# A change to a kernel

A Trainium2 kernel in Tile for eight cores. Each change is traced through the code before it is run; then its result is given, and at the end why.

## The inputs

From the reference program:

~~~python
kernel_name = 'mk_vit_tower_d1_tok_img512_r4_fbbe28'
~~~

The reference program's inputs, by name, type and shape, before any split over the cores:

~~~text
x: bfloat16 [8, 1, 128, 128]
L0_tok_W1_w: bfloat16 [128, 256]
L0_tok_W1_b: bfloat16 [128]
L0_tok_W1_sw: bfloat16 [128, 256]
L0_tok_W1_sb: bfloat16 [128]
L0_tok_W2_w: bfloat16 [128, 256]
L0_tok_W2_b: bfloat16 [128]
L0_tok_W2_sw: bfloat16 [128, 256]
L0_tok_W2_sb: bfloat16 [128]
L0_tok_W3_w: bfloat16 [128, 128]
L0_tok_W3_b: bfloat16 [128]
L0_tok_eps_in1: bfloat16 [256]
L0_tok_eps_out1: bfloat16 [128]
L0_tok_eps_in2: bfloat16 [256]
L0_tok_eps_out2: bfloat16 [128]
L0_attn_Wqkv: bfloat16 [384, 128]
L0_attn_bqkv: bfloat16 [384]
L0_attn_Wproj: bfloat16 [128, 128]
L0_attn_bproj: bfloat16 [128]
L0_ffn_ln_g: bfloat16 [128]
L0_ffn_ln_b: bfloat16 [128]
L0_ffn_wg_group: bfloat16 [128, 4]
L0_ffn_wg_inner: bfloat16 [4, 128, 8]
L0_ffn_W1: bfloat16 [4, 8, 128, 512]
L0_ffn_b1: bfloat16 [4, 8, 512]
L0_ffn_W2: bfloat16 [4, 8, 512, 128]
L0_ffn_b2: bfloat16 [4, 8, 128]
L0_ffn_gln_g: bfloat16 [4, 128]
L0_ffn_gln_b: bfloat16 [4, 128]
~~~

## The kernel

This version passes the check below.

~~~python
import math
import ml_dtypes
import numpy as np
from concourse import bass, mybir
BF = mybir.dt.bfloat16
F32 = mybir.dt.float32
A = mybir.ActivationFunctionType
OP = mybir.AluOpType
AX = mybir.AxisListType
EPS = 1e-5
EPS2 = EPS * EPS / (1 + EPS)
def input_shard_spec():
    g = ("core_a", "core_b")
    return {
        "x": (("core_a", "core_b", "hbm"), None, None, None),
        "L0_ffn_W1": (g, "hbm", None, None),
        "L0_ffn_W2": (g, "hbm", None, None),
        "L0_ffn_b1": (g, "hbm", None),
        "L0_ffn_b2": (g, "hbm", None),
    }
def _hilo(a):
    hi = a.astype(ml_dtypes.bfloat16)
    lo = (a - hi.astype(np.float64)).astype(ml_dtypes.bfloat16)
    return hi, lo
def _split3(v):
    p = []
    for _ in range(3):
        p.append(float(ml_dtypes.bfloat16(v - sum(p))))
    return p
def _order():
    return np.arange(64).reshape(16, 2, 2).transpose(1, 0, 2).reshape(64)
def _consts():
    bf = ml_dtypes.bfloat16
    pos = np.arange(64, dtype=np.float64)[:, None]
    div = np.exp(np.arange(0, 128, 2, dtype=np.float64) * (-math.log(10000.0) / 128))
    pe = np.stack([np.sin(pos * div), np.cos(pos * div)], -1).reshape(64, 128)
    pe = pe[_order()]
    h1, l1 = _hilo((pe - pe.mean(1, keepdims=True)).T)
    h2, l2 = _hilo(pe)
    c1 = np.concatenate([h1, l1, np.concatenate([h2, l2], 0)], 1).astype(bf)
    fr = 1.0 / 10000.0 ** (np.arange(0, 16, 2, dtype=np.float64) / 16)
    th = np.outer(_order().astype(np.float64), fr)
    idx = (np.arange(128) % 16) // 2
    m0 = np.arange(128) % 32 < 16
    cf = np.zeros((128, 131), np.float32)
    cf[:, 0:64] = np.cos(th)[:, idx].T
    cf[:, 64:128] = np.sin(th)[:, idx].T
    cf[:, 128] = 0.25 * m0
    cf[:, 129] = 0.25 * ~m0
    cf[:, 130] = 1.0
    return c1, cf
def kernel(tc, ins, outs):
    nc = tc.nc
    T, V, S, G, SP = nc.tensor, nc.vector, nc.scalar, nc.gpsimd, nc.sync
    out = outs[0]
    c1_d, cf_d = [nc.inline_tensor(a, name=n) for a, n in zip(_consts(), ("c1", "cf"))]
    i_ = lambda n: ins["L0_" + n]
    col = lambda d: d.rearrange("(c p) -> p c", p=128)
    with (
        tc.manual_schedule(),
        tc.sbuf_pool(name="sb", bufs=1) as pool,
        tc.psum_pool(name="ps", bufs=1) as pp,
    ):
        def sb(shape, dt, name):
            return pool.tile(shape, dt, name=name)
        def mm(o, l, r, start=True, stop=True, **k):
            return T.matmul(o, l, r, start=start, stop=stop, **k)
        bc = lambda ap, n: ap.to_broadcast([128, n])
        zall = sb([128, 2, 8, 32], BF, "zall")
        wall = nc.dram_tensor("wall", [32, 2, 8, 32], BF)
        recs = [sb([128, 2, 8, 32], BF, f"rec{e}") for e in range(4)]
        every = [sb([128, 256], BF, f"every{h}") for h in range(2)]
        hct_ = pp.tile([128, 512], F32, name="hct")
        res_ = pp.tile([128, 512], F32, name="res")
        hct, res = hct_[:, 0:64], res_[0:64, 0:128]
        def bank(pl, name, tag, bufs):
            return pl.tile([128, 512], F32, name=name, tag=tag, bufs=bufs)
        xt = sb([8, 8, 256], BF, "xt")
        cc1 = sb([128, 640], BF, "cc1")
        cen, eye = cc1[:, 0:128], cc1[:, 128:256]
        cf = sb([128, 131], F32, "cf")
        w1 = sb([128, 256], BF, "w1")
        w2 = sb([128, 256], BF, "w2")
        sw1 = sb([128, 256], BF, "sw1")
        sw2 = sb([128, 256], BF, "sw2")
        eps = sb([128, 6], BF, "eps")
        bb = sb([128, 2], BF, "bb")
        sbb = sb([128, 2], BF, "sbb")
        w3 = sb([128, 128], BF, "w3")
        wqkv = sb([128, 3, 128], BF, "wqkv")
        wproj = sb([128, 128], BF, "wproj")
        bcols = sb([128, 5], BF, "bcols")
        wgi = sb([128, 4, 8], BF, "wgi")
        wgg = sb([128, 4], BF, "wgg")
        lng = sb([128, 2], BF, "lng")
        glng = sb([128, 4], BF, "glng")
        glnb = sb([128, 128], BF, "glnb")
        fw1 = sb([128, 4, 512], BF, "fw1")
        fw2 = sb([128, 4, 4, 128], BF, "fw2")
        fb1 = sb([128, 4, 4], BF, "fb1")
        fb2 = sb([128, 4], BF, "fb2")
        S.preload_act_table_set("abs_reciprocal_sqrt_and_small")
        onesb = sb([128, 128], BF, "onesb")
        V.memset(onesb[:], 1.0)
        G.dma_start(out=eps[:, 2:4], in_=col(i_("tok_eps_in2")))
        G.affine_select(
            out=eye, in_=onesb[:], pattern=[[-1, 128]], compare_op=OP.is_equal, fill=0.0, base=0, channel_multiplier=1
        )
        for k in range(2):
            G.dma_start(out=sbb[:, k : k + 1], in_=col(i_(f"tok_W{k + 1}_sb")))
            G.dma_start(out=bb[:, k : k + 1], in_=col(i_(f"tok_W{k + 1}_b")))
        G.dma_start(out=cc1[:, 384:640], in_=c1_d[:, :])
        G.dma_start(out=cf[:], in_=cf_d[:, :])
        ld = lambda o, i: SP.dma_start(out=o, in_=i)
        ld(eps[:, 4:5], col(i_("tok_eps_out1")))
        ld(eps[:, 5:6], col(i_("tok_eps_out2")))
        ld(eps[:, 0:2], col(i_("tok_eps_in1")))
        ld(xt[:].rearrange("b a (r c) -> b (a r) c", c=16), ins["x"][0, 0].rearrange("h (b c) -> b h c", c=16))
        ld(w1[:], i_("tok_W1_w")[:, :])
        ld(sw1[:], i_("tok_W1_sw")[:, :])
        ld(w2[:], i_("tok_W2_w")[:, :])
        ld(sw2[:], i_("tok_W2_sw")[:, :])
        ld(w3[:], i_("tok_W3_w")[:, :])
        ld(wqkv[:, 0:2, :], i_("attn_Wqkv")[0:256, :].rearrange("(t p) c -> p t c", p=128))
        ld(bcols[:, 1:4], col(i_("attn_bqkv")))
        ld(bcols[:, 0:1], col(i_("tok_W3_b")))
        ld(wqkv[:, 2, :], i_("attn_Wqkv")[256:384, :])
        ld(wproj[:], i_("attn_Wproj")[:, :])
        ld(bcols[:, 4:5], col(i_("attn_bproj")))
        ld(lng[:, 0:1], col(i_("ffn_ln_g")))
        ld(lng[:, 1:2], col(i_("ffn_ln_b")))
        ld(wgi[:], i_("ffn_wg_inner").rearrange("g d e -> d g e"))
        ld(wgg[:], i_("ffn_wg_group")[:, :])
        ld(fw1[:], i_("ffn_W1").rearrange("a b d h -> d (a b) h"))
        ld(fb1[:], i_("ffn_b1").rearrange("a b (p c) -> p (a b) c", c=4))
        ld(fw2[:], i_("ffn_W2").rearrange("a b (p c) d -> p (a b) c d", c=4))
        ld(fb2[:], i_("ffn_b2").rearrange("a b d -> d (a b)"))
        ld(glng[:], i_("ffn_gln_g").rearrange("g d -> d g"))
        V.memset(glnb[:], 0.0)
        ld(glnb[32:36, :], i_("ffn_gln_b")[:, :])
        pid = SP.partition_id()
        epsc = sb([128, 1], F32, "epsc")
        V.memset(epsc[:], 2.0**-60)
        epsw = sb([128, 2, 128], BF, "epsw")
        epsr = sb([128, 2], BF, "epsr")
        V.memset(epsw[:], 0.0)
        V.memset(epsr[:], 0.0)
        for k in (3, 2, 1):
            for n, v in enumerate((EPS, EPS2)):
                V.memset(epsw[0:k, n, :], _split3(v)[k - 1])
                V.memset(epsr[0:k, 1 - n : 2 - n], _split3(v)[k - 1])
        onef = sb([128, 128], BF, "onef")
        V.memset(onef[:], 1.0)
        onesd = sb([128, 128], BF, "onesd")
        V.memset(onesd[:], 1.0 / 128)
        browb = sb([64, 40], F32, "browb")
        G.memset(browb[:], 0.0)
        G.memset(browb[:, 36:40], -1e30)
        gwall = sb([128, 40], F32, "gwall")
        wt = sb([128, 128], BF, "wt")
        fr = sb([128, 128], BF, "fr")
        wtT = sb([128, 128], BF, "wtT")
        bhi, blo = sb([128, 128], BF, "bhi"), sb([128, 128], BF, "blo")
        G.memset(gwall[:], 0.0)
        vblk = sb([128, 640], BF, "vblk")
        oblk = sb([128, 640], BF, "oblk")
        G.memset(vblk[:], 0.0)
        G.memset(oblk[:], 0.0)
        def blk(tl, s2):
            v = tl[s2 * 64 : s2 * 64 + 64, :].rearrange("p (a x) -> p a x", x=320)[:, :, s2 * 32 : s2 * 32 + 288]
            return v.rearrange("p a (t y) -> p a t y", y=144)[:, :, :, 0:16]
        V.tensor_scalar(out=cen, in0=eye, scalar1=-1.0 / 128, scalar2=None, op0=OP.add)
        e2 = eye.rearrange("p (i two) -> p i two", two=2)
        p2 = cc1[:, 256:384].rearrange("p (i two) -> p i two", two=2)
        V.tensor_scalar(out=p2[:, :, 0], in0=e2[:, :, 1], scalar1=-1.0, scalar2=None, op0=OP.mult)
        V.tensor_copy(p2[:, :, 1], e2[:, :, 0])
        neye = sb([128, 128], BF, "neye")
        S.activation(neye[:], eye, A.Copy, scale=-1.0)
        eye2 = sb([128, 64], BF, "eye2")
        eyef = sb([128, 128], F32, "eyef")
        S.activation(eyef[:], eye, A.Copy)
        dms = []
        def dm(n):
            for _ in range(n):
                mm(res_[:, 128:256], eye, eye, start=not dms, skip_group_check=True)
                dms.append(1)
        pxy_cm = tc.psum_pool(name="pxy", bufs=1)
        pxy = pxy_cm.__enter__()
        pair = lambda n: pxy.tile([128, 2, 512], F32, name=n, tag="xy")
        pa_cm = tc.psum_pool(name="pa", bufs=1)
        pa = pa_cm.__enter__()
        dm(19)
        ab = sb([128, 6], F32, "ab")
        fe = sb([128, 6], F32, "fe")
        V.scalar_tensor_tensor(out=ab[:], in0=eps[:], scalar=-1.0, in1=eps[:], op0=OP.mult, op1=OP.max)
        S.activation(ab[:], ab[:], A.Abs_reciprocal_sqrt, bias=epsc[:])
        S.preload_act_table_set("mish")
        px = pair("px")[:, 0, 0:128].rearrange("p (c t) -> p c t", c=2)
        for c in range(2):
            for k in range(8):
                mm(
                    px[:, c, :].rearrange("p (h k b j) -> p k b h j", h=2, k=8, b=2)[:, k],
                    xt[:, k, c * 128 : (c + 1) * 128], eye[:8, :8].rearrange("p (b h j) -> p b h j", b=2, h=2),
                )
        xT = sb([128, 2, 64], BF, "xT")
        V.tensor_tensor(out=fe[:], in0=ab[:], in1=eps[:], op=OP.mult)
        deo = sb([128, 2, 128], BF, "deo")
        for j in range(2):
            V.tensor_scalar(out=deo[:, j, :], in0=eye, scalar1=fe[:, 4 + j : 5 + j], scalar2=None, op0=OP.mult)
        V.tensor_copy(xT[:], px)
        xe = sb([128, 2, 2, 64], BF, "xe")
        def scale_x(j):
            V.tensor_tensor(
                out=xe[:, j], in0=px, in1=fe[:, 2 * j : 2 * j + 2].unsqueeze(2).to_broadcast([128, 2, 64]), op=OP.mult
            )
        wT = sb([128, 2, 2, 2, 128], BF, "wT")
        wtile = lambda n: bank(pa, n, "w", 4)
        def tr(n, m, rh):
            d = wtile(n)[:, 0:256].rearrange("p (c h) -> p c h", c=2)
            for c in range(2):
                mm(d[:, c, :], m[:, c * 128 : (c + 1) * 128], rh)
            return d
        bn = sb([128, 2], F32, "bn")
        def bias(j):
            V.scalar_tensor_tensor(
                out=bn[:, j : j + 1], in0=sbb[:, j : j + 1], scalar=fe[:, 4 + j : 5 + j], in1=bb[:, j : j + 1],
                op0=OP.mult, op1=OP.add,
            )
        def linear(j, k, g_):
            for c in range(2):
                mm(g_, wT[:, j, k, c, :], (xe[:, j] if k else xT)[:, c, :], start=k + c == 0, stop=k + c == 2)
        d0 = tr("pw0", w1, eye)
        S.activation(wT[:, 0, 0], d0, A.Copy)
        scale_x(0)
        bias(0)
        d1 = tr("psw0", sw1, deo[:, 0, :])
        V.tensor_copy(wT[:, 0, 1], d1)
        d2 = tr("pw1", w2, eye)
        S.activation(wT[:, 1, 0], d2, A.Copy)
        scale_x(1)
        dm(1)
        d3 = tr("psw1", sw2, deo[:, 1, :])
        S.activation(wT[:, 1, 1], d3, A.Copy)
        pg0 = wtile("pg0")[:, 0:64]
        linear(0, 0, pg0)
        linear(0, 1, pg0)
        p3 = wtile("p3")
        mm(p3[:, 0:256], w3[:], cc1[:, 0:256])
        gate = sb([128, 64], F32, "gate")
        S.activation(gate[:], pg0, A.Mish, bias=bn[:, 0:1])
        bias(1)
        w3T = sb([128, 2, 128], BF, "w3T")
        S.activation(w3T[:].rearrange("p a b -> p (a b)"), p3[:, 0:256], A.Copy)
        pg1 = wtile("pg1")[:, 0:64]
        linear(1, 0, pg1)
        linear(1, 1, pg1)
        wqT = sb([128, 5, 128], BF, "wqT")
        pq = [wtile(f"pq{t}") for t in range(2)]
        for t in (1, 0):
            mm(pq[t][:, 0:256], wqkv[:, t, :], cc1[:, 128:384])
        S.activation(wqT[:, 2:4, :].rearrange("p a b -> p (a b)"), pq[1][:, 0:256], A.Copy)
        S.preload_act_table_set("abs_reciprocal_sqrt_and_small")
        xi = sb([128, 64], BF, "xi")
        V.scalar_tensor_tensor(out=xi[:], in0=pg1, scalar=bn[:, 1:2], in1=gate[:], op0=OP.add, op1=OP.mult)
        mm(hct, eye, cc1[:, 384:448], stop=False)
        mm(hct, eye, cc1[:, 448:512], start=False, stop=False)
        pb = wtile("pb")[:, 0:6].rearrange("p (b a) -> p b a", a=2)
        for ty in range(2):
            w = cc1[:, 128 + ty * 128 : 256 + ty * 128]
            for b in range(3):
                mm(pb[:, b, ty : ty + 1], w, bcols[:, 1 + b // 2 : 2 + b // 2])
        mm(hct, cen, bc(bcols[:, 0:1], 64), start=False, stop=False)
        mm(hct, w3T[:, 0, :], xi[:], start=False)
        V.tensor_copy(wqT[:, 0:2, :].rearrange("p a b -> p (a b)"), pq[0][:, 0:256])
        pv = wtile("pv")[:, 0:64]
        mm(pv, epsw[:, 0, :], onef[:, 0:64], stop=False)
        pbm = sb([128, 3, 2], F32, "pbm")
        V.tensor_tensor(out=pbm[:], in0=pb, in1=cf[:, 128:131].unsqueeze(2).to_broadcast([128, 3, 2]), op=OP.mult)
        hs = sb([128, 64], BF, "hs")
        V.tensor_copy(hs[:], hct)
        sq = sb([128, 64], BF, "sq")
        V.tensor_tensor(out=sq[:], in0=hs[:], in1=hs[:], op=OP.mult)
        par = sb([128, 2, 64], BF, "par")
        G.tensor_copy(par[:], cf[:, 128:130].unsqueeze(2).to_broadcast([128, 2, 64]))
        rb = sb([128, 3, 64], BF, "rb")
        rbt = sb([128, 3, 2, 64], F32, "rbt")
        G.tensor_tensor(
            out=rbt[:], in0=cf[:, 0:128].rearrange("p (k c) -> p k c", k=2).unsqueeze(1).to_broadcast([128, 3, 2, 64]),
            in1=pbm[:].unsqueeze(3).to_broadcast([128, 3, 2, 64]), op=OP.mult,
        )
        G.tensor_tensor(out=rb[:], in0=rbt[:, :, 0, :], in1=rbt[:, :, 1, :], op=OP.add)
        G.tensor_tensor(out=eye2[:], in0=eye[:, 0:64], in1=eye[:, 64:128], op=OP.add)
        for s2 in range(2):
            G.memset(blk(oblk, s2), 1.0)
        for t in (wt, wtT, fr, bhi, blo):
            G.memset(t[:], 0.0)
        pqk = [wtile(n)[:, 0:128].rearrange("p (b t) -> p b t", b=2) for n in ("pqq", "pqk")]
        for qk in (0, 1):
            for ty in range(2):
                mm(pqk[qk][:, ty, :], wqT[:, 2 * qk + ty, :], hs[:])
        mm(pv, onesd[:], sq[:], start=False)
        pvp = pair("pvp")
        mm(pvp[:, 0, 0:128], wqkv[:, 2, :], eye)
        mm(pvp[:, 1, 0:256], wproj[:], cc1[:, 0:256])
        dm(16)
        rsm = sb([128, 64], F32, "rsm")
        S.activation(rsm[:], pv, A.Abs_reciprocal_sqrt)
        wpT = sb([128, 2, 128], BF, "wpT")
        S.activation(wqT[:, 4, :], pvp[:, 0, 0:128], A.Copy)
        S.activation(wpT[:].rearrange("p a b -> p (a b)"), pvp[:, 1, 0:256], A.Copy)
        S.preload_act_table_set("natural_log_exp_and_others")
        rt = sb([128, 2, 2, 64], F32, "rt")
        cs = cf[:, 0:128].rearrange("p (a b) -> p a b", a=2)
        rot = sb([128, 2, 64], F32, "rot")
        for qk in (0, 1):
            V.tensor_tensor(out=rt[:, qk], in0=pqk[qk], in1=cs, op=OP.mult)
        for qk in (0, 1):
            V.tensor_tensor(out=rot[:, qk, :], in0=rt[:, qk, 0, :], in1=rt[:, qk, 1, :], op=OP.add)
        kr = sb([128, 64], BF, "kr")
        qr = sb([128, 64], BF, "qr")
        qm = sb([128, 2, 64], BF, "qm")
        for qk, t in enumerate((qr, kr)):
            V.tensor_tensor(out=t[:], in0=rot[:, qk, :], in1=rsm[:], op=OP.mult)
        V.tensor_tensor(out=qm[:], in0=qr[:].unsqueeze(1).to_broadcast([128, 2, 64]), in1=par[:], op=OP.mult)
        aT = sb([128, 2, 64], BF, "aT")
        V.tensor_tensor(
            out=aT[:], in0=hs[:].unsqueeze(1).to_broadcast([128, 2, 64]),
            in1=rsm[:].unsqueeze(1).to_broadcast([128, 2, 64]), op=OP.mult,
        )
        pa_cm.__exit__(None, None, None)
        pb_cm = tc.psum_pool(name="pb", bufs=1, reuse_waits="tile")
        pbp = pb_cm.__enter__()
        PS = pbp.tile([128, 4, 512], F32, name="PS")
        PT = pair("PT")
        qs = [rb[:, 0:2, :].rearrange("p a b -> p (a b)"), qm[:].rearrange("p a b -> p (a b)")]
        ks = [rb[:, 2, :], kr[:]]
        pn = lambda s: PS[:, s, 0:64]
        pt = lambda s: PT[(s % 2) * 64 : (s % 2) * 64 + 64, s // 2, 0:128]
        rows = lambda s: slice(32 * s, 32 * s + 32)
        terms = ((0, 0), (0, 1), (1, 1), (1, 0))
        for n, (a, b) in enumerate(terms):
            for s in range(4):
                mm(pn(s), qs[a][rows(s), :], ks[b][rows(s), :], start=n == 0, stop=n == 3, tile_position=(32 * s, 0))
        mx = sb([128, 4], BF, "mx")
        V.reduce_max(out=mx[:], in_=PS[:, :, 0:64], axis=AX.X)
        for n, (a, b) in enumerate(terms):
            for s in range(4):
                mm(
                    pt(s), ks[b][rows(s), :], qs[a][rows(s), :], start=n == 0, stop=False,
                    tile_position=(32 * s, 64 * (s % 2)),
                )
        pvv = hct_[:, 128:256]
        mm(pvv, aT[:].rearrange("p a b -> p (a b)"), wqT[:, 4, :], start=False, skip_group_check=True)
        dm(2)
        for s in range(4):
            mm(pt(s), mx[:, s : s + 1].to_broadcast([128, 64]), neye[:], start=False, tile_position=(0, 64 * (s % 2)))
        for s2 in range(2):
            src = pvv[s2 * 64 : s2 * 64 + 64, :].rearrange("p (a x t d) -> p a x t d", a=2, x=2, t=2)[:, :, s2]
            V.tensor_copy(blk(vblk, s2), src)
        pT = sb([128, 2, 2, 64], BF, "pT")
        S.activation(pT[:].rearrange("p a t q -> p a (t q)"), PT[:, :, 0:128], A.Exp)
        S.preload_act_table_set("abs_reciprocal_sqrt_and_small")
        mm(res, eye2[:], cc1[:, 512:640], stop=False)
        for b in (0, 4):
            mm(res, bc(bcols[:, b : b + 1], 64), eye, start=False, stop=False)
        pb_cm.__exit__(None, None, None)
        pd_cm = tc.psum_pool(name="pd", bufs=1, reuse_waits="tile")
        pd = pd_cm.__enter__()
        pz, po, pbr = bank(pd, "pz", "z", 1)[:, 0:64], bank(pd, "po", "o", 1)[:, 0:64], bank(pd, "pbr", "b", 1)[0:64, 0:32]
        pv2 = bank(pd, "pv2", "v", 1)[:, 0:64]
        for o, bl in ((pz, oblk), (po, vblk)):
            for j in range(4):
                mm(o, bl[:, j * 128 : (j + 1) * 128], pT[:, j // 2, j % 2, :], start=j == 0, stop=j == 3)
        gsc = sb([128, 1], F32, "gsc")
        V.tensor_scalar(out=gsc[:], in0=lng[:, 0:1], scalar1=(1 + EPS) ** -0.5, scalar2=None, op0=OP.mult)
        V.tensor_copy(gwall[:, 32:36], wgg[:])
        V.tensor_scalar(
            out=gwall[:, 0:32], in0=wgi[:].rearrange("p a b -> p (a b)"), scalar1=gsc[:], scalar2=None, op0=OP.mult
        )
        rz = sb([128, 64], F32, "rz")
        V.reciprocal(out=rz[:], in_=pz)
        oT = sb([128, 64], BF, "oT")
        V.tensor_tensor(out=oT[:], in0=po, in1=rz[:], op=OP.mult)
        mm(hct, cen, bc(bcols[:, 4:5], 64), start=False, stop=False, skip_group_check=True)
        mm(hct, wpT[:, 0, :], bc(bcols[:, 3:4], 64), start=False, stop=False, skip_group_check=True)
        mm(res, bc(bcols[:, 3:4], 64), wpT[:, 1, :], start=False, stop=False)
        mm(res, xi[:], w3T[:, 1, :], start=False, stop=False)
        mm(pbr, bc(lng[:, 1:2], 64), wgi[:].rearrange("p a b -> p (a b)"))
        pvn = pair("pvn")[0:64, 0, 0:2]
        mm(pv2, epsw[:, 1, :], onef[:, 0:64], stop=False)
        mm(pvn, onef[:, 0:64], epsr[:], stop=False)
        S.activation(browb[:, 0:32], pbr, A.Copy)
        dm(4)
        mm(hct, wpT[:, 0, :], oT[:], start=False, skip_group_check=True)
        mm(res, oT[:], wpT[:, 1, :], start=False)
        sq2 = sb([128, 64], BF, "sq2")
        S.activation(sq2[:], hct, A.Square)
        hs2 = sb([128, 64], F32, "hs2")
        V.tensor_copy(hs2[:], hct)
        hg = sb([128, 64], F32, "hg")
        V.tensor_scalar(out=hg[:], in0=hct, scalar1=gsc[:], scalar2=None, op0=OP.mult)
        dm(3)
        mm(pv2, onesd[:], sq2[:], start=False)
        mm(pvn, sq2[:], onesd[:, 0:2], start=False)
        r2 = sb([128, 64], F32, "r2")
        rn = sb([64, 2], F32, "rn")
        S.activation(r2[:], pv2, A.Abs_reciprocal_sqrt)
        S.activation(rn[:], pvn, A.Abs_reciprocal_sqrt)
        base = sb([64, 128], F32, "base")
        S.activation(base[:], res, A.Copy)
        S.preload_act_table_set("natural_log_exp_and_others")
        pd_cm.__exit__(None, None, None)
        pxy_cm.__exit__(None, None, None)
        pc_cm = tc.psum_pool(name="pc", bufs=1, reuse_waits="tile")
        pc = pc_cm.__enter__()
        hbank = lambda n: bank(pc, n, "h", 3)
        ybank = lambda n: bank(pc, n, "y", 3)
        first = [hbank(f"ph0{c}")[:] for c in range(3)] + [hct_[:]]
        plr = ybank("plr")[0:64, 0:40]
        mm(plr, hs2[:], gwall[:])
        pb1 = ybank("pb1")[:, 0:16]
        pfr = ybank("pfr")[0:64, 0:128]
        mm(pfr, hs2[:], eyef[:])
        zT = sb([128, 64], BF, "zT")
        pieces = ((0, 16), (16, 32), (32, 64))
        for lo, hi in ((0, 16), (16, 64)):
            V.tensor_tensor(out=zT[:, lo:hi], in0=hg[:, lo:hi], in1=r2[:, lo:hi], op=OP.mult)
        G.tensor_copy(sb([128, 2], F32, "fence0")[:], bcols[:, 1:3])
        with tc.collective(
            replica_groups=[list(range(8))],
            shared_outs=[zall[:], wall[:, :, :, :], ] + [r[:] for r in recs + every],
            sems=11,
        ) as cc:
            lnbf = sb([128, 1], F32, "lnbf")
            zb = sb([128, 64], BF, "zb")
            for n, (lo, hi) in enumerate(pieces):
                part = zall[:, lo // 32, :, lo % 32 : lo % 32 + hi - lo]
                inc = cc.remote_dma_broadcast_einops(part, zT[:, lo:hi], remote_sem=cc.sems[n], local_sem=cc.sems[10], repeat="R p f -> S p R f")
                cc.wait_inc(cc.sems[n], inc, acquire=[part])
            G.tensor_copy(bhi[0:64, :], base[:])
            G.tensor_tensor(out=blo[0:64, :], in0=base[:], in1=bhi[0:64, :], op=OP.subtract)
            G.tensor_copy(lnbf[:], lng[:, 1:2])
            G.tensor_scalar(out=zb[:], in0=zT[:], scalar1=lnbf[:], scalar2=None, op0=OP.add)
            lg = sb([64, 5, 8], F32, "lg")
            lgf = lg[:].rearrange("p a b -> p (a b)")
            V.scalar_tensor_tensor(
                out=lgf[:, 0:32], in0=plr[:, 0:32], scalar=rn[:, 0:1], in1=browb[:, 0:32], op0=OP.mult, op1=OP.add
            )
            V.scalar_tensor_tensor(
                out=lgf[:, 32:40], in0=plr[:, 32:40], scalar=rn[:, 1:2], in1=browb[:, 32:40], op0=OP.mult, op1=OP.add
            )
            w1v = fw1[:].rearrange("p e (h c) -> p e c h", c=4)
            for e in range(4):
                for c in range(4):
                    mm(pb1[:, e * 4 + c : e * 4 + c + 1], w1v[:, e, c, :], lng[:, 1:2])
            dm(2)
            m8 = sb([64, 5, 8], F32, "m8")
            for i in range(5):
                V.max(out=m8[:, i, :], in_=lg[:, i, :])
            dl = sb([64, 45], F32, "dl")
            V.tensor_tensor(
                out=dl[:, 0:40].rearrange("p (a b) -> p a b", a=5), in0=lg[:], in1=m8[:, :, 0:1].to_broadcast([64, 5, 8]),
                op=OP.subtract,
            )
            V.tensor_tensor(out=dl[:, 40:45], in0=m8[:, :, 1], in1=m8[:, :, 0], op=OP.subtract)
            ex = sb([64, 45], F32, "ex")
            S.activation(ex[:], dl[:], A.Exp)
            fb1f = sb([128, 4, 4], F32, "fb1f")
            V.tensor_tensor(out=fb1f[:], in0=pb1.rearrange("p (e c) -> p e c", e=4), in1=fb1[:], op=OP.add)
            mk = sb([64, 5, 8], F32, "mk")
            V.tensor_tensor(out=mk[:], in0=lg[:], in1=m8[:, :, 1:2].to_broadcast([64, 5, 8]), op=OP.is_ge)
            fb2f = sb([128, 4], F32, "fb2f")
            V.tensor_copy(fb2f[:], fb2[:])
            glngf = sb([128, 4], F32, "glngf")
            V.tensor_copy(glngf[:], glng[:])
            sm = sb([64, 5], F32, "sm")
            V.tensor_scalar(out=sm[:], in0=ex[:, 40:45], scalar1=1.0, scalar2=None, op0=OP.add)
            V.tensor_tensor(out=mk[:], in0=ex[:, 0:40].rearrange("p (a b) -> p a b", a=5), in1=mk[:], op=OP.mult)
            V.reciprocal(out=sm[:], in_=sm[:])
            V.tensor_tensor(out=wt[0:64, 0:40].rearrange("p (a b) -> p a b", a=5), in0=mk[:], in1=sm[:].unsqueeze(2).to_broadcast([64, 5, 8]), op=OP.mult)
            zf = zall[:].rearrange("p h a b -> p (h a b)")
            iwb = sb([128, 4, 512], BF, "iwb")
            hb = [[sb([128, 512], BF, f"h{e}_{c}") for c in range(4)] for e in range(4)]
            ys = {}
            ses = []
            nh = [4]
            def hnext(n):
                nh[0] += 1
                b = {4: hct_, 0: res_}.get(nh[0] % 5)
                return (hbank(n) if b is None else b)[:]
            def up_mm(ph, e, c):
                mm(ph, w1v[:, e, c, :], zf)
            def up_act(ph, e, c, on_act):
                if on_act:
                    S.activation(hb[e][c][:], ph, A.Relu, bias=fb1f[:, e, c : c + 1])
                else:
                    V.tensor_scalar(
                        out=hb[e][c][:], in0=ph, scalar1=fb1f[:, e, c : c + 1], scalar2=0.0, op0=OP.add, op1=OP.max
                    )
            def up(e, c, on_act):
                ph = hnext(f"ph{e}{c}")
                up_mm(ph, e, c)
                up_act(ph, e, c, on_act)
            def down(e, cs, half=None):
                if e not in ys:
                    if e < 2:
                        ys[e] = [(ybank(f"py{e}")[:], 0, 512)]
                    else:
                        ys[e] = [(ybank(f"py{e}{h}")[:, 0:256], 256 * h, 256 * h + 256) for h in range(2)]
                for y, lo, hi in ys[e] if half is None else ys[e][half : half + 1]:
                    for c in cs:
                        mm(y, fw2[:, e, c, :], hb[e][c][:, lo:hi], start=c == 0, stop=c == 3)
            def send(e):
                se = sb([128, 2, 8, 32], BF, f"se{e}")
                ses.append(se)
                for h, (y, lo, hi) in enumerate(ys[e]):
                    V.scalar_tensor_tensor(
                        out=se[:].rearrange("p h a b -> p (h a b)")[:, lo:hi], in0=y, scalar=fb2f[:, e : e + 1],
                        in1=iwb[:, e, lo:hi], op0=OP.add, op1=OP.mult,
                    )
                    if e == 3:
                        inc = cc.remote_dma_broadcast_einops(
                            recs[e][:, h], se[:, h], remote_sem=cc.sems[6 + h], local_sem=cc.sems[10], rearrange="R p S f -> S p R f"
                        )
                        cc.wait_inc(cc.sems[6 + h], inc, acquire=[recs[e][:, h]])
                if e < 3:
                    inc = cc.remote_dma_broadcast_einops(
                        recs[e][:], se[:], remote_sem=cc.sems[4 + e // 2], local_sem=cc.sems[10], rearrange="R p h S f -> S p h R f"
                    )
                    if e == 0:
                        return inc
                    first_inc = (inc0, [recs[0][:]]) if e == 1 else (0, [])
                    cc.wait_inc(cc.sems[4 + e // 2], inc + first_inc[0], acquire=first_inc[1] + [recs[e][:]])
            for lo, hi in pieces:
                for c in range(2):
                    mm(
                        first[c].rearrange("p (h r t) -> p h r t", h=2, r=8)[:, lo // 32, :, lo % 32 : lo % 32 + hi - lo],
                        w1v[:, 0, c, :], zall[:, lo // 32, :, lo % 32 : lo % 32 + hi - lo],
                    )
            for c in range(2, 4):
                up_mm(first[c], 0, c)
            for c in range(2):
                up_act(first[c], 0, c, True)
            ph10 = hnext("ph10")
            up_mm(ph10, 1, 0)
            pwt = ybank("pwt")[:, 0:64]
            mm(pwt, wt[:], eye[:, :64])
            up_act(first[2], 0, 2, False)
            V.tensor_copy(wtT[:, 0:64], pwt)
            inc = cc.remote_dma_broadcast_einops(
                wall[:, :, :, :], wtT[0:32, 0:64].rearrange("p (h f) -> p h f", h=2), remote_sem=cc.sems[3], local_sem=cc.sems[10],
                repeat="R p h f -> S p h R f",
            )
            cc.wait_inc(cc.sems[3], inc, acquire=[wall[:, :, :, :]])
            for e in range(4):
                SP.dma_start(
                    out=iwb[:, e, :],
                    in_=wall[bass.ds(pid * 4 + e, 1), :, :, :].rearrange("e h r t -> e (h r t)").to_broadcast([128, 512]),
                )
            up_act(first[3], 0, 3, False)
            up_act(ph10, 1, 0, True)
            down(0, [0])
            for c in range(1, 4):
                up(1, c, c != 2)
                down(0, [c])
                if c == 1:
                    S.activation(fr[0:64, :], pfr, A.Copy, scale=rn[:, 1:2])
            up(2, 0, False)
            for c in range(1, 4):
                down(1, [c - 1])
                up(2, c, True)
            down(1, [3])
            inc0 = send(0)
            up(3, 0, True)
            down(2, [0], 0)
            send(1)
            up(3, 1, False)
            up(3, 2, True)
            up(3, 3, True)
            S.preload_act_table_set("abs_reciprocal_sqrt_and_small")
            down(2, range(1, 4), 0)
            down(2, range(4), 1)
            send(2)
            for h in range(2):
                down(3, range(4), h)
            send(3)
            halves = range(2)
            tok = lambda t, h: t[:, :, 32 * h : 32 * h + 32]
            py = [hbank(f"pyc{h}")[:, 0:128].rearrange("p (g t) -> p g t", g=4) for h in halves]
            pv3 = [ybank(f"pv3{h}")[:, 0:128].rearrange("p (g t) -> p g t", g=4) for h in halves]
            pgb = hbank("pgb")[:, 0:256].rearrange("p (g t) -> p g t", g=4)
            gwb = sb([128, 4, 64], F32, "gwb")
            for g in range(4):
                mm(pgb[:, g, :], eye[:, 32 + g : 33 + g].to_broadcast([128, 128]), wtT[:, 0:64])
            for g in range(4):
                S.activation(gwb[:, g, :], pgb[:, g, :], A.Copy, scale=glngf[:, g : g + 1])
            for h in halves:
                mm(pv3[h], epsw[:, 0, :], onef[:].rearrange("p (g t) -> p g t", g=4), stop=False)
                mm(py[h], cen, zb[:, 32 * h : 32 * h + 32].unsqueeze(1).to_broadcast([128, 4, 32]), stop=False)
            sq3 = sb([128, 4, 64], BF, "sq3")
            yg = sb([128, 4, 64], BF, "yg")
            r3 = sb([128, 4, 64], BF, "r3")
            tg = sb([128, 2, 4, 32], BF, "tg")
            def add(e, h):
                for r in range(2):
                    mm(py[h], cen, recs[e][:, h, r::2, :], start=False, stop=e == 3 and r == 1)
            for e in range(3):
                for h in halves:
                    add(e, h)
            for h in halves:
                add(3, h)
                S.activation(tok(sq3, h), py[h], A.Square)
                V.tensor_tensor(out=tok(yg, h), in0=py[h], in1=tok(gwb, h), op=OP.mult)
            for h in halves:
                mm(pv3[h], onesd[:], tok(sq3, h), start=False)
                S.activation(tok(r3, h), pv3[h], A.Abs_reciprocal_sqrt)
            pf = [hct_[0:32, 0:128], res_[32:64, 0:128]]
            mine = lambda t, h: t[:, 32 * h : 32 * h + 32]
            for n, (l, r) in enumerate(((eye, bhi), (eye, blo), (eye, fr), (wtT, glnb))):
                for h in halves:
                    mm(pf[h], mine(l, h), r[:], start=n == 0, stop=False, tile_position=(0, 32 * h))
            for h in halves:
                V.tensor_tensor(out=tg[:, h], in0=tok(yg, h), in1=tok(r3, h), op=OP.mult)
            fin = [sb([64, 128], BF, f"fin{h}") for h in halves]
            for h in halves:
                rows = slice(32 * h, 32 * h + 32)
                for g in range(4):
                    mm(pf[h], tg[:, h, g, :], eye, start=False, stop=g == 3, tile_position=(0, 32 * h))
                if h == 0:
                    S.activation(fin[h][rows, :], pf[h], A.Copy)
                else:
                    V.tensor_copy(fin[h][rows, :], pf[h])
                inc = cc.remote_dma_broadcast_einops(
                    every[h][:], fin[h][rows, :], remote_sem=cc.sems[8 + h], local_sem=cc.sems[10], repeat="R (q j) f -> S (R q) (j f)",
                    sizes={"j": 2},
                )
                cc.wait_inc(cc.sems[8 + h], inc, acquire=[every[h][:]])
            cc.wait_inc(
                cc.sems[10], len(cc.triggers) * nc.gpsimd.remote_dma_broadcast_local_sem_inc,
                acquire_for_writing=[zT[:], wtT[:]] + [t[:] for t in ses + fin], block_collective=True,
            )
            flat = out[:, :, :].flatten().rearrange("(p f) -> p f", p=128)
            for h in halves:
                SP.dma_start(out=flat[:, 256 * h : 256 * h + 256], in_=every[h][:])
        pc_cm.__exit__(None, None, None)
~~~

## The check

Each version is built for the chip and then run in the instruction-level simulator with its race detector on. The run must end, and the outputs must be finite and agree with the reference within bounds. A version can fail by a data race, a semaphore race, a deadlock, NaN or inf, wrong values, a read of memory that it has not written, or a refusal by the build. The simulator fills memory that was never written with NaN and refuses most reads of bytes that still belong to an earlier tile. Tile gives a tile its slot at its first write; tiles of one tag take their slots in the order in which the code first writes them, while other ready work may be reordered; a deadlock over slots is found when the kernel is built.

## Change 1, to the kernel above

~~~diff
--- before.py
+++ after.py
@@ -260,6 +260,8 @@
             mm(pq[t][:, 0:256], wqkv[:, t, :], cc1[:, 128:384])
         S.activation(wqT[:, 2:4, :].rearrange("p a b -> p (a b)"), pq[1][:, 0:256], A.Copy)
         S.preload_act_table_set("abs_reciprocal_sqrt_and_small")
+        seen = sb([128, 3], F32, "seen")
+        V.tensor_tensor(out=seen[:, 0:1], in0=gate[:, 0:1], in1=bn[:, 1:2], op=OP.add)
         xi = sb([128, 64], BF, "xi")
         V.scalar_tensor_tensor(out=xi[:], in0=pg1, scalar=bn[:, 1:2], in1=gate[:], op0=OP.add, op1=OP.mult)
         mm(hct, eye, cc1[:, 384:448], stop=False)
@@ -278,10 +280,11 @@
         V.tensor_tensor(out=pbm[:], in0=pb, in1=cf[:, 128:131].unsqueeze(2).to_broadcast([128, 3, 2]), op=OP.mult)
         hs = sb([128, 64], BF, "hs")
         V.tensor_copy(hs[:], hct)
+        par = sb([128, 2, 64], BF, "par")
+        G.tensor_copy(par[:], cf[:, 128:130].unsqueeze(2).to_broadcast([128, 2, 64]))
         sq = sb([128, 64], BF, "sq")
         V.tensor_tensor(out=sq[:], in0=hs[:], in1=hs[:], op=OP.mult)
-        par = sb([128, 2, 64], BF, "par")
-        G.tensor_copy(par[:], cf[:, 128:130].unsqueeze(2).to_broadcast([128, 2, 64]))
+        V.tensor_copy(seen[:, 1:2], par[:, 0, 0:1])
         rb = sb([128, 3, 64], BF, "rb")
         rbt = sb([128, 3, 2, 64], F32, "rbt")
         G.tensor_tensor(
@@ -379,6 +382,7 @@
         )
         rz = sb([128, 64], F32, "rz")
         V.reciprocal(out=rz[:], in_=pz)
+        V.tensor_copy(seen[:, 2:3], po[:, 0:1])
         oT = sb([128, 64], BF, "oT")
         V.tensor_tensor(out=oT[:], in0=po, in1=rz[:], op=OP.mult)
         mm(hct, cen, bc(bcols[:, 4:5], 64), start=False, stop=False, skip_group_check=True)
@@ -386,22 +390,33 @@
         mm(res, bc(bcols[:, 3:4], 64), wpT[:, 1, :], start=False, stop=False)
         mm(res, xi[:], w3T[:, 1, :], start=False, stop=False)
         mm(pbr, bc(lng[:, 1:2], 64), wgi[:].rearrange("p a b -> p (a b)"))
-        pvn = pair("pvn")[0:64, 0, 0:2]
+        pvnt = pair("pvn")
+        pvn, pb1 = pvnt[0:64, 0, 0:2], pvnt[:, 1, 0:16]
+        w1v = fw1[:].rearrange("p e (h c) -> p e c h", c=4)
+        b1q = [(e, c) for e in range(4) for c in range(4)]
+        def b1mm(n):
+            for _ in range(n):
+                e, c = b1q.pop(0)
+                mm(pb1[:, e * 4 + c : e * 4 + c + 1], w1v[:, e, c, :], lng[:, 1:2])
         mm(pv2, epsw[:, 1, :], onef[:, 0:64], stop=False)
         mm(pvn, onef[:, 0:64], epsr[:], stop=False)
         S.activation(browb[:, 0:32], pbr, A.Copy)
         dm(4)
+        b1mm(4)
         mm(hct, wpT[:, 0, :], oT[:], start=False, skip_group_check=True)
         mm(res, oT[:], wpT[:, 1, :], start=False)
         sq2 = sb([128, 64], BF, "sq2")
         S.activation(sq2[:], hct, A.Square)
+        hg = sb([128, 64], F32, "hg")
+        V.tensor_scalar(out=hg[:], in0=hct, scalar1=gsc[:], scalar2=None, op0=OP.mult)
         hs2 = sb([128, 64], F32, "hs2")
         V.tensor_copy(hs2[:], hct)
-        hg = sb([128, 64], F32, "hg")
-        V.tensor_scalar(out=hg[:], in0=hct, scalar1=gsc[:], scalar2=None, op0=OP.mult)
         dm(3)
+        b1mm(3)
         mm(pv2, onesd[:], sq2[:], start=False)
         mm(pvn, sq2[:], onesd[:, 0:2], start=False)
+        b1mm(5)
+        b1mm(4)
         r2 = sb([128, 64], F32, "r2")
         rn = sb([64, 2], F32, "rn")
         S.activation(r2[:], pv2, A.Abs_reciprocal_sqrt)
@@ -418,7 +433,6 @@
         first = [hbank(f"ph0{c}")[:] for c in range(3)] + [hct_[:]]
         plr = ybank("plr")[0:64, 0:40]
         mm(plr, hs2[:], gwall[:])
-        pb1 = ybank("pb1")[:, 0:16]
         pfr = ybank("pfr")[0:64, 0:128]
         mm(pfr, hs2[:], eyef[:])
         zT = sb([128, 64], BF, "zT")
@@ -449,14 +463,11 @@
             V.scalar_tensor_tensor(
                 out=lgf[:, 32:40], in0=plr[:, 32:40], scalar=rn[:, 1:2], in1=browb[:, 32:40], op0=OP.mult, op1=OP.add
             )
-            w1v = fw1[:].rearrange("p e (h c) -> p e c h", c=4)
-            for e in range(4):
-                for c in range(4):
-                    mm(pb1[:, e * 4 + c : e * 4 + c + 1], w1v[:, e, c, :], lng[:, 1:2])
-            dm(2)
             m8 = sb([64, 5, 8], F32, "m8")
             for i in range(5):
                 V.max(out=m8[:, i, :], in_=lg[:, i, :])
+            fb1f = sb([128, 4, 4], F32, "fb1f")
+            V.tensor_tensor(out=fb1f[:], in0=pb1.rearrange("p (e c) -> p e c", e=4), in1=fb1[:], op=OP.add)
             dl = sb([64, 45], F32, "dl")
             V.tensor_tensor(
                 out=dl[:, 0:40].rearrange("p (a b) -> p a b", a=5), in0=lg[:], in1=m8[:, :, 0:1].to_broadcast([64, 5, 8]),
@@ -465,8 +476,6 @@
             V.tensor_tensor(out=dl[:, 40:45], in0=m8[:, :, 1], in1=m8[:, :, 0], op=OP.subtract)
             ex = sb([64, 45], F32, "ex")
             S.activation(ex[:], dl[:], A.Exp)
-            fb1f = sb([128, 4, 4], F32, "fb1f")
-            V.tensor_tensor(out=fb1f[:], in0=pb1.rearrange("p (e c) -> p e c", e=4), in1=fb1[:], op=OP.add)
             mk = sb([64, 5, 8], F32, "mk")
             V.tensor_tensor(out=mk[:], in0=lg[:], in1=m8[:, :, 1:2].to_broadcast([64, 5, 8]), op=OP.is_ge)
             fb2f = sb([128, 4], F32, "fb2f")
@@ -543,6 +552,7 @@
                 up_act(first[c], 0, c, True)
             ph10 = hnext("ph10")
             up_mm(ph10, 1, 0)
+            down(0, [0])
             pwt = ybank("pwt")[:, 0:64]
             mm(pwt, wt[:], eye[:, :64])
             up_act(first[2], 0, 2, False)
@@ -559,7 +569,6 @@
                 )
             up_act(first[3], 0, 3, False)
             up_act(ph10, 1, 0, True)
-            down(0, [0])
             for c in range(1, 4):
                 up(1, c, c != 2)
                 down(0, [c])
~~~

### Trace

1. Hunks in order.
- `seen` [128,3] F32 is added; a VectorE add of `gate` and `bn` goes into column 0.
- The GpSimd write of `par` moves ahead of `sq`; a VectorE copy of `par` goes to `seen[:, 1:2]`.
- A VectorE copy of `po[:, 0:1]` goes to `seen[:, 2:3]`.
- `pvn` becomes half 0 of `pvnt` (pool `pxy`, tag "xy"), and `pb1` is half 1. `w1v` moves up, and `b1mm` runs the bias matmuls in portions of 4, 3, 5 and 4.
- `hg` and `hs2` swap.
- `pb1` leaves tag "y". The old matmul loop and `dm(2)` go.
- `fb1f` moves ahead of `dl`.
- `down(0, [0])` moves ahead of `pwt`.

2. `seen`. Column 0 reads `gate`, written by `S.activation(gate[:], pg0, A.Mish...)`, and `bn[:, 1:2]`, written by `bias(1)`. Both are issued earlier. Column 1 reads `par` after `G.tensor_copy(par[:], ...)`, which needs only `cf` from a DMA. GpSimd work ahead of it does not depend on this VectorE copy, so no cycle forms. Column 2 reads `po` in PSUM, one PSUM input, after the j=3 matmul with `stop`. The three columns are disjoint, nothing reads them, and all operands start at partition 0. The tile adds 12 bytes of data per partition, padded to 32.

3. `b1mm`. The portions sum to 4+3+5+4 = 16, and `b1q` holds 4×4 = 16 pairs, so `pop` never meets an empty list. Each matmul writes one fp32 column of `pb1`, with K=128 rows of `w1v[:, e, c, :]` (128 columns, step 4) and `lng[:, 1:2]`. `fw1` and `lng` are loaded by earlier `ld` calls, so PE may wait on the large load, but that load depends on no PE work.

4. Does a `start=True` in `pb1` damage the open group of `pvn`? `pair` gives [128,2,512] F32, that is 4096 bytes, two banks. `pvn` lies in half 0 and `pb1` in half 1. The Trainium skill states that first_mm clears bits over the 2 KiB bank holding the output, and no other bank. The 16 matmuls each start and stop alone, and clearing bits leaves earlier columns' data. The open groups of `hct`, `res` and `pv2` are in other banks too. This closes on the `pair` shape.

5. The slot of `pvnt`. Tag "xy" has one slot; the previous tile `PT` is last read by the Exp `S.activation(pT...)`, issued before. `mm(pvn, ..., stop=False)` is still the first write.

6. The swap. `hg` and `hs2` both read `hct` on VectorE, after `sq2` on ScalarE; neither output feeds the other. The later `mm(plr, hs2...)` still follows its producer.

7. Removed `dm(2)`. It wrote only `res_[:, 128:256]`, which no reader uses; `ph10` later starts afresh in `res_`. No needed wait goes with it.

8. Tag "y", three slots. Order before: plr, pfr, pb1, pwt, py0, py1. Order after: plr, pfr, py0, pwt, py1, py20, py21, py30, py31, pv30, pv31. `py0` is the third tile and takes an unused slot. `pwt` succeeds `plr`, whose last reader is the second `lgf` op, issued before. `py1` needs one free slot, and `pfr` is last read by `S.activation(fr...)` at c == 1, before `down(1, [0])`. `py20` needs one too, and `py0` is read by `send(0)`, traced before `down(2, [0], 0)`. `py21` finds a free slot as well; `py30` succeeds `py1` after `send(1)`; `py31` succeeds `py20` after `send(2)`; `pv30` and `pv31` succeed `py21` and `py30`, read in `send(2)` and `send(3)`. No slot waits on an instruction behind its own on a queue.

9. `down(0, [0])` early. It needs `hb[0][0]`, made by `up_act(first[0], 0, 0, True)` on ScalarE from `first[0]`, already complete. PE then goes to `pwt`, which needs `wt` from VectorE. VectorE does not wait on this PE work first. `py0` stays an open group over c = 0..3, alone in its bank.

10. Lifetime of `pb1`. Its last matmul precedes `pxy_cm.__exit__(None, None, None)`. Its only reader, `V.tensor_tensor(out=fb1f[:], in0=pb1...)`, is traced after that exit, inside the collective and after `pc` opens. Before the change `pb1` was a tile of `pc`, so reader and pool agreed. Is there still PSUM that `pc` does not use? `hct_` and `res_` take 2 banks, tag "h" 3, tag "y" 3: 8 of 8. The two banks of `pvnt` therefore belong to tiles of `pc`.

11. Which tile overwrites half 1? If "h" lies lowest, the "xy" pair covers two "h" slots and half 1 goes to `ph01`; its first write is `mm(first[c]...)` in the `pieces` loop, after `fb1f` in the text. If "y" lies lowest, `pfr` can hold it, written before `fb1f`. The placement lines are not printed.

12. Take the mild case. Is the `ph01` write on PE ordered after the VectorE read? PE waits for `zall` pieces, produced from `zT`, which VectorE writes before `fb1f`. That wait says nothing about `fb1f`. `up_act(first[0]...)` does use `fb1f`, but it follows the matmul. The remaining guard is the `reuse_waits="tile"` wait. It holds only if the release of `pvnt` counts an accessor traced after the pool was closed. Releases depend on all accessors, which could save this; but the closing line precedes the read, so the printed lines do not supply that edge.

13. Weighing. Arithmetic, tags, flags and the `seen` copies hold. The one real fault is the read of `pb1` beyond `pxy_cm.__exit__`, in a bank that `pc` hands to another tile. A PE write against a VectorE read of one bank with no printed order is the likeliest first failure; a refused stale read or a build refusal are near alternatives, and a release that counts the late reader would give a pass. Forecast: failure by an unordered access.

Verdict before the run: it fails with a data race (chance of passing: 38 in 100).

### Result

The version deadlocked.

~~~text
concourse.bass_interp.DeadlockException: Deadlock detected!
Core 0, ins I-532, BassTilePoolBoundary (release boundary of pool pxy) from kernel.py::428 deadlocked waiting for instruction I-573, InstTensorTensor from kernel.py::470 to complete in instruction I-532
Core 0, ins I-532, BassTilePoolBoundary (release boundary of pool pxy) from kernel.py::428 deadlocked waiting for instruction I-891, BassTileRelease from test.py::544 to start in instruction I-532
Core 0, ins I-533, BassTilePoolBoundary (alloc boundary of pool pc) from kernel.py::430 deadlocked waiting for instruction I-532, BassTilePoolBoundary (release boundary of pool pxy) from kernel.py::428 to start in instruction I-533
Core 0, ins I-540, InstMatmult from kernel.py::67 deadlocked waiting for instruction I-533, BassTilePoolBoundary (alloc boundary of pool pc) from kernel.py::430 to complete in instruction I-540
Core 0, ins I-542, InstMatmult from kernel.py::67 deadlocked waiting for instruction I-533, BassTilePoolBoundary (alloc boundary of pool pc) from kernel.py::430 to complete in instruction I-542
Core 0, ins I-542, InstMatmult from kernel.py::67 deadlocked waiting for instruction I-540, InstMatmult from kernel.py::67 to start in instruction I-542
Core 0, ins I-564, InstTensorScalarPtr from kernel.py::460 deadlocked waiting for instruction I-540, InstMatmult from kernel.py::67 to complete in instruction I-564
Core 0, ins I-564, InstTensorScalarPtr from kernel.py::460 deadlocked waiting for instruction I-533, BassTilePoolBoundary (alloc boundary of pool pc) from kernel.py::430 to complete in instruction I-564
Core 0, ins I-565, InstTensorScalarPtr from kernel.py::463 deadlocked waiting for instruction I-540, I
~~~

## Trying a fix

Step 10 found the late read. I-532, the release of pxy at line 428, waits for I-573, the `fb1f` read at 470. VectorE has I-564 (460) first, which waits for I-540, the `plr` matmul; that waits for I-533, hence I-532. The message is cut; VectorE's link is likely.

~~~diff
--- before.py
+++ after.py
@@ -425,4 +425,6 @@
         S.activation(base[:], res, A.Copy)
         S.preload_act_table_set("natural_log_exp_and_others")
+        fb1f = sb([128, 4, 4], F32, "fb1f")
+        V.tensor_tensor(out=fb1f[:], in0=pb1.rearrange("p (e c) -> p e c", e=4), in1=fb1[:], op=OP.add)
         pd_cm.__exit__(None, None, None)
         pxy_cm.__exit__(None, None, None)
@@ -467,6 +469,4 @@
             for i in range(5):
                 V.max(out=m8[:, i, :], in_=lg[:, i, :])
-            fb1f = sb([128, 4, 4], F32, "fb1f")
-            V.tensor_tensor(out=fb1f[:], in0=pb1.rearrange("p (e c) -> p e c", e=4), in1=fb1[:], op=OP.add)
             dl = sb([64, 45], F32, "dl")
             V.tensor_tensor(
~~~

With the `fb1f` add traced before `pxy` closes, its release waits only for work that needs nothing from `pc`. All 16 bias matmuls precede the add, and `fb1` comes from an independent load, so VectorE forms no new cycle. No tile or space is added. The remaining risk is a second fault hidden by the deadlock, such as the new tag "y" order or the early `down(0, [0])`; both recount cleanly, so a pass is likely. Chance of passing: 90 in 100.

The patched version passed the check.

The run confirms that tracing the `fb1f` add before `pxy` closes ends the deadlock, and no second fault showed; the patched version was not run on a chip. The patch cures the fault. It adds some order: the `zT` multiplies on VectorE now stand behind the last nine bias matmuls and the `fb1` load as well. They already waited for the `fw1` load, because `r2` needs the second `pv2` matmul, which follows the first seven bias matmuls on the TensorE queue. Copying `pb1` to SBUF before the close, and letting the add read that copy where it stood, is another possible mend; it was not run.

## Why change 1 failed

A pool's release waits for every reader of its tiles, even one traced after the close, and the next pool on its bytes waits for that release; the message shows both edges. Before the change `pb1 = ybank("pb1")[:, 0:16]` belonged to `pc`, so its late reader held up no boundary that its own engine's earlier work needed. The BassTileRelease in the message is likely that of `pvnt`; the printed code does not settle this.

On a chip. The build stops while the instructions are being ordered, so no program exists and nothing reaches a chip.

The trace in hindsight. Step 10 found the place. Step 12 then went wrong: it noted that "Releases depend on all accessors, which could save this", yet held that "the closing line precedes the read, so the printed lines do not supply that edge". Step 13 likewise expected a pass if the late reader were counted. Neither followed that edge to its end.

The lines that close the cycle through `plr` and `lgf` are all printed, so it could be suspected before the run; that `plr` waits at the boundary of `pc` is shown by the message. Step 13's data race could not occur, because the same edge orders the new pool's writes behind the read.

Step 12 also looked only at the `ph01` write and not at `mm(plr, hs2[:], gwall[:])`, an earlier matmul into `pc`. Step 11's question of which bank overlaps did not decide the result. Step 8's slot check looked at tags inside `pc` only, and so missed a wait between pools. The patched version agrees with the steps on arithmetic, tags and flags: with the late read gone, the rest of the change passed.

To carry over. When a tile moves to another pool, look for a read traced after that pool closes; if that reader depends on a tile of the next pool, through its own operands or, where the order is fixed as by `tc.manual_schedule()` here, through work ahead of it on its engine's queue, and the next pool waits for the release, counting the reader makes a cycle. Where the next pool waits for the release and no cycle forms, the same edge protects the read.
